# A change to a kernel

A Trainium2 kernel in raw Bass. Each change is traced through the code before it is run; then its result is given, and at the end why.

## The inputs

From the reference program:

~~~python
kernel_name = 'mk_xattn_ffn_d1_seqx_r8_934b3d'
~~~

The reference program's inputs, by name, type and shape:

~~~text
x: float32 [64, 64, 128]
ctx_1024: float32 [64, 64, 128]
L0_xattn_Wq: float32 [128, 128]
L0_xattn_bq: float32 [128]
L0_xattn_Wk: float32 [128, 128]
L0_xattn_bk: float32 [128]
L0_xattn_Wv: float32 [128, 128]
L0_xattn_bv: float32 [128]
L0_xattn_Wo: float32 [128, 128]
L0_xattn_bo: float32 [128]
L0_ffn_shared_w1: float32 [256, 128]
L0_ffn_shared_w2: float32 [128, 256]
L0_ffn_expert_w1: float32 [8, 256, 128]
L0_ffn_expert_w2: float32 [8, 128, 256]
L0_ffn_router_w: float32 [8, 128]
L0_ffn_ln_gamma: float32 [128]
L0_ffn_ln_beta: float32 [128]
~~~

## The kernel

This version passes the check below. Parts that the changes do not touch are left out, as marked.

~~~python
from contextlib import ExitStack
import concourse.bass as bass
from concourse import mybir
ALU = mybir.AluOpType
ACT = mybir.ActivationFunctionType
X = mybir.AxisListType.X
F32 = mybir.dt.float32
F16 = mybir.dt.float16
BF16 = mybir.dt.bfloat16
I32 = mybir.dt.int32
P = 128
D = 128
S = 64
HEADS, HD = 16, 8
QUADS = HEADS // 4
TILE = 128
CH = 256
NB = CH // S
EXPERTS = 8
FE = 256
BLOCKS = EXPERTS + 1
LN_EPS = 1e-5
VW = HD + 1
LNE = 4.1588830833596715
ROW = 2 * D + 4
GATE, TOKEN = 2 * D, 2 * D + 1
def block_program(nc, x, ctx_in, Wq, bq, Wk, bk, Wv, bv, Wo, bo, sw1, sw2, ew1, ew2, rw, gamma, beta, out):
    TOKENS = x.shape[0]
    NCH = TOKENS // CH
    NT = TOKENS // TILE
    SLOTS = -(-((TOKENS + EXPERTS * (TILE - 1)) // TILE) // 8) * 8
    STEPS = SLOTS // 2
    NOWHERE = float(2 * TOKENS)
    SCALE = float(HD) ** -0.5
    W_LOADS = 21
    qk_dram = nc.dram_tensor("qk_terms", (NCH, 2, 4, 4, 32, CH), F16).ap()
    by_expert = nc.dram_tensor("rows_by_expert", (EXPERTS * TOKENS, ROW), F32).ap()
    with ExitStack() as stack:
        def sb(name, shape, dt=F32):
            return stack.enter_context(nc.sbuf_tensor(name, shape, dt))
        def sem(name):
            return stack.enter_context(nc.semaphore(name))
        ident = sb("ident", [P, P])
        identb = sb("identb", [P, P], BF16)
        identh = sb("identh", [P, P], F16)
# ... lines 46 to 69 left out
        t2 = sb("t2", [P, BLOCKS, 2, D], F16)
        zeros = sb("zeros", [P, ROW])
        lne = sb("lne", [P, 1])
        x_in = sb("x_in", [P, 2, 2, D])
# ... lines 74 to 80 left out
        xn = sb("xn", [P, 2, 2, D])
        xcT = sb("xcT", [P, 2, 4, TILE])
        qk_hl = sb("qk_hl", [P, 2, 2, CH], F16)
        q_t = sb("q_t", [P, 2, QUADS, CH], F16)
# ... lines 85 to 101 left out
        nmr2 = sb("nmr2", [P, 2])
        rows = sb("rows", [P, 2, 2, ROW])
        hT32 = sb("hT32", [P, CH])
        top = sb("top", [P, 2])
# ... lines 106 to 118 left out
        before = sb("before", [P, P], BF16)
# ... lines 120 to 138 left out
        sl_start = sb("sl_start", [P, SLOTS])
        sl_n = sb("sl_n", [P, SLOTS])
        sl_j = sb("sl_j", [P, SLOTS])
        sl_last = sb("sl_last", [P, SLOTS])
        sl_off = sb("sl_off", [P, SLOTS])
        sl_row = sb("sl_row", [P, SLOTS])
        sl_v1 = sb("sl_v1", [P, SLOTS])
        sl_v2 = sb("sl_v2", [P, SLOTS])
        valid = sb("valid", [P, SLOTS])
        sl_ec = sb("sl_ec", [P, SLOTS])
        sl_base = sb("sl_base", [P, SLOTS])
        tab = sb("tab", [1, 2, SLOTS], I32)
        in_rows = sb("in_rows", [P, 4, 2, ROW])
        h32 = sb("h32", [P, 2, CH])
        h_hi = sb("h_hi", [P, 2, CH], F16)
        h_lo = sb("h_lo", [P, 2, CH], F16)
        g32 = sb("g32", [P, 2, 2, 2, CH])
        g_hi = sb("g_hi", [P, 2, 2, 2, CH], F16)
        g_lo = sb("g_lo", [P, 2, 2, 2, CH], F16)
        sh_out = sb("sh_out", [P, 2, 2, D])
        ex_out = sb("ex_out", [P, 2, 2, D])
        o_sum = sb("o_sum", [P, 2, D])
        o_rows = sb("o_rows", [P, 2, 2, D])
        o_idx_f = sb("o_idx_f", [P, 2])
        o_idx = sb("o_idx", [P, 2, 2], I32)
        banks = [stack.enter_context(nc.psum_tensor(f"bank{i}", [P, 512], F32)) for i in range(8)]
        A = banks[0:2]
        ST = banks[2:4]
        AV = banks[4]
        M0, M1, M2 = banks[5:8]
        XT = (banks[0], banks[7])
        F1 = ((banks[1], banks[2]), (banks[3], banks[4]))
        YY = (banks[5], banks[6])
        w_loaded = sem("w_loaded")
        ffn_w_loaded = sem("ffn_w_loaded")
        xc_loaded = [sem("xc_loaded0"), sem("xc_loaded1")]
        res_loaded = [sem("res_loaded0"), sem("res_loaded1")]
        terms_stored = sem("terms_stored")
        terms_loaded = [sem("terms_loaded0"), sem("terms_loaded1")]
        region_cleared = sem("region_cleared")
        scattered = [sem("scattered0"), sem("scattered1")]
        rows_loaded = [sem(f"rows_loaded{m}") for m in range(4)]
        out_stored = [sem("out_stored0"), sem("out_stored1")]
        consts = sem("consts")
        vconsts = sem("vconsts")
        w_turned = sem("w_turned")
        w_kept = sem("w_kept")
        bv_proj = sem("bv_proj")
        bo_ready = sem("bo_ready")
        signs = sem("signs")
        t_turned = sem("t_turned")
        t_kept = sem("t_kept")
        stats_done = sem("stats_done")
        xn_ready = sem("xn_ready")
# ... lines 193 to 236 left out
        o_chain = sem("o_chain")
        pchain = sem("pchain")
        counts_done = sem("counts_done")
        tab_done = sem("tab_done")
        h_turned = sem("h_turned")
        h32_done = sem("h32_done")
        h_done = sem("h_done")
# ... lines 244 to 248 left out
        sum_done = sem("sum_done")
        o_done = sem("o_done")
        EARLY, LATE = (3, NCH - 5), NCH + 2
        def chunks(eng, body):
            for c in range(EARLY[0]):
                body(c, c % 2, c)
            with eng.Fori(EARLY[0], EARLY[1] - 1, 2) as c:
                body(c, 1, EARLY[0])
                body(c + 1, 0, EARLY[0] + 1)
            for c in range(EARLY[1], LATE):
                body(c, c % 2, c)
        def twos(c, r, shift):
            return (c + (shift + 2 - (r + shift) % 2)) * 8
        def carry_waits(eng):
            eng.sem_inc(carried, 1)
        def v_sums(hp):
            return M1[64 * hp:64 * hp + 64, 0:CH].rearrange("p (bq pp d) -> p bq pp d", pp=2, d=HD)
        def v_part(t, r, hp, lo=0, hi=HD):
            return t[64 * hp:64 * hp + 64, r].rearrange("p b (q hp) pp d -> p hp (b q) pp d", hp=2)[:, hp, :, :, lo:hi]
        def has(j):
            return 0 <= j < NCH
        def steps(eng, body):
            for u in range(4):
                body(u, u % 4, u)
            with eng.Fori(4, STEPS - 7, 4) as u:
                for m in range(4):
                    body(u + m, m, 4 + m)
            for u in range(STEPS - 4, STEPS):
                body(u, u % 4, u)
        def fours(u, m):
            return (u + (4 - m)) * 8
        block = stack.enter_context(nc.Block())
        x_v = x.rearrange("(c t p) d -> c p t d", p=P, t=2)
        c_v = ctx_in.rearrange("(c t p) d -> c p t d", p=P, t=2)
        @block.sync
        def _(sp):
            def load_xc(c, r):
                sp.dma_start(x_in[:, r], x_v[c]).then_inc(xc_loaded[r], 16)
                sp.dma_start(c_in[:, r], c_v[c]).then_inc(xc_loaded[r], 16)
            load_xc(0, 0)
            for i, w in enumerate((Wq, Wk, Wv)):
                sp.dma_start(w_in[:, i, :], w).then_inc(w_loaded, 16)
            for p in range(2):
                sp.dma_start(w_in[:, 3, 64 * p:64 * p + 64].rearrange("o (q r) -> o q r", q=QUADS),
                             Wo.rearrange("o (q p r) -> o p q r", q=QUADS, p=2)[:, p]).then_inc(w_loaded, 16)
            sp.dma_start(rw_in[:, :], rw).then_inc(w_loaded, 16)
            with nc.allow_non_contiguous_dma(reason="512 bytes of biases"):
                for i, b in enumerate((bq, bk)):
                    for m in range(4):
# ... lines 298 to 312 left out
            for e in range(EXPERTS):
                sp.dma_start(by_expert[e * TOKENS:e * TOKENS + TILE], zeros[:, :]).then_inc(region_cleared, 16)
            def store_terms(c):
                sp.wait_ge(qk_lo_done, (c + 1) * 2)
                for qk in range(2):
                    for t in range(4):
                        part = t % 2 if qk == 0 else t // 2
                        sp.dma_start(qk_dram[c, qk, :, t], qk_hl[:, qk, part, :]).then_inc(terms_stored, 16)
            def load_terms(c, r, used):
                sp.wait_ge(terms_stored, (c + 1) * 128)
                carry_waits(sp)
                if used:
                    sp.wait_ge(st_done, (c - 1) * 4)
                sp.dma_start(q_t[:, r], qk_dram[c, 0].rearrange("m t (d q) n -> (m t d) q n", q=QUADS)).then_inc(terms_loaded[r], 16)
                for m in range(4):
                    sp.dma_start(k_t[32 * m:32 * m + 32, r, :, :, m, :].rearrange("p q b s -> p (q b) s"),
                                 qk_dram[c, 1, m].rearrange("t (d q) (b s) -> (t d) (q b) s", q=QUADS, s=S)).then_inc(terms_loaded[r], 16)
            def load_res(c, r, used):
                if used:
                    sp.wait_ge(x2_done, c - 1)
                sp.dma_start(x_res[:, r], x_v[c]).then_inc(res_loaded[r], 16)
# ... lines 334 to 340 left out
            store_terms(1)
            def body(c, r, k):
                if has(k + 1):
                    load_terms(c + 1, 1 - r, k + 1 >= 2)
                if has(k):
                    load_res(c, r, k >= 2)
                if has(k + 2):
                    if has(k + 4):
                        sp.wait_ge(xc_turned, c + 3)
                        load_xc(c + 4, r)
                    store_terms(c + 2)
            chunks(sp, body)
            sp.wait_ge(tab_done, 1)
            sp.wait_ge(scattered[0], NCH * 16)
            sp.wait_ge(scattered[1], NCH * 16)
            def body(u, m, k):
                if k >= 4:
                    sp.wait_ge(o_done, u - 3)
                    carry_waits(sp)
                for i in range(2):
                    row = sp.value_load(tab[0:1, 0, bass.ds(u * 2 + i, 1)], min_val=0, max_val=EXPERTS * TOKENS - TILE)
                    sp.dma_start(in_rows[:, m, i, :], by_expert[bass.ds(row, TILE), :]).then_inc(rows_loaded[m], 16)
            steps(sp, body)
            for r in range(2):
                sp.wait_ge(out_stored[r], STEPS * 16)
        @block.gpsimd
        def _(pool):
            n = [0]
            def then(ins):
                n[0] += 1
                ins.then_inc(pchain, 1)
                pool.wait_ge(pchain, n[0])
            nc.gpsimd.memset(minus_half[:, :], -0.5)
            nc.gpsimd.memset(ones_b[:, :], 1.0)
# ... lines 375 to 385 left out
            iotas = ((rank8[:, :], [[-1, EXPERTS]], EXPERTS, 0), (region8[:, :], [[TOKENS, EXPERTS]], 0, 0),
                     (iota8[:, :], [[1, EXPERTS]], 0, 0), (token_no[:, :], [[TILE, 2]], 0, 1),
                     (thr[:], [[0, EXPERTS], [TILE, NT]], 0, 0), (slot_no[:, :], [[1, SLOTS]], 0, 0),
                     (part_no[:, :], [[0, 1]], 0, 1))
            for o, pat, base, cm in iotas:
# ... lines 391 to 396 left out
            def normalise(c, r, k):
                pool.wait_ge(stats_done, c + 1)
                if k >= 2:
                    pool.wait_ge(xc_turned, c - 1)
                ins = nc.gpsimd.tensor_tensor(rstd[:, r], veps[:, r], minus_half[:, :], ALU.pow)
                ins.then_inc(xn_ready, 1)
                pool.wait_ge(xn_ready, c * 3 + 1)
                carry_waits(pool)
                for i in range(2):
                    nc.gpsimd.tensor_scalar(xn[:, r, i, :], x_in[:, r, i, :], mv[:, r, i, 0:1], rstd[:, r, i:i + 1],
                                            ALU.subtract, ALU.mult).then_inc(xn_ready, 1)
            for c in range(3):
                normalise(c, c % 2, c)
            pool.wait_ge(bo_ready, 1)
            pool.wait_ge(region_cleared, EXPERTS * 16)
            def e_low(T, i, k):
                pool.wait_ge(e32_done, T * 2 + 2)
                if k >= 2:
                    pool.wait_ge(av_done, T - 1)
                hi, lo = (t[:, i, 1].rearrange("p a b c -> p (a b c)") for t in (e_hi, e_lo))
                nc.gpsimd.tensor_tensor(lo, e32[:, 1].rearrange("p a b c -> p (a b c)"), hi,
                                        ALU.subtract).then_inc(e_lo_done[1], 1)
            def body(c, r, k):
                if has(k):
                    e_low(c * 2, 0, 2 * k)
                if has(k + 3):
                    normalise(c + 3, 1 - r, k + 3)
                if has(k - 1):
                    pool.wait_ge(res_loaded[1 - r], twos(c, r, -1))
                    nc.gpsimd.tensor_tensor(x_res[:, 1 - r], x_res[:, 1 - r], b_row[:, :].unsqueeze(1).to_broadcast([P, 2, D]),
                                            ALU.add).then_inc(res_ready, 1)
                if has(k):
                    e_low(c * 2 + 1, 1, 2 * k + 1)
                if has(k - 1):
                    pool.wait_ge(stats2_done, c)
                    if k >= 2:
                        pool.wait_ge(n2_done, (c - 1) * 2)
                    nc.gpsimd.tensor_tensor(rstd2[:, :], w2var[:, :], minus_half[:, :], ALU.pow).then_inc(rstd2_done, 1)
                    pool.wait_ge(rstd2_done, c * 2 - 1)
                    nc.gpsimd.tensor_tensor(nmr2[:, :], negmean2[:, :], rstd2[:, :], ALU.mult).then_inc(rstd2_done, 1)
                if has(k - 2):
                    pool.wait_ge(dest_done, c - 1)
                    pool.wait_ge(row_done, c - 1)
                    carry_waits(pool)
                    for i in range(2):
                        nc.gpsimd.indirect_dma_start(by_expert, bass.IndirectOffsetOnAxis(ap=dest[:, r, i:i + 1], axis=0),
                                                     rows[:, r, i, :], None).then_inc(scattered[r], 16)
            chunks(pool, body)
            def add_and_store(u, m, k):
                r = m % 2
                pool.wait_ge(parts_done, u + 1)
                if k >= 1:
                    pool.wait_ge(o_done, u)
                nc.gpsimd.tensor_tensor(o_sum[:], sh_out[:, r], ex_out[:, r], ALU.add).then_inc(sum_done, 1)
                pool.wait_ge(sum_done, u + 1)
                if k >= 2:
                    pool.wait_ge(out_stored[r], twos(u, r, -2) * 2)
                nc.gpsimd.tensor_tensor(o_rows[:, r], o_sum[:], in_rows[:, m, :, D:2 * D], ALU.add).then_inc(o_done, 1)
                pool.wait_ge(o_done, u + 1)
                carry_waits(pool)
                for i in range(2):
                    nc.gpsimd.indirect_dma_start(out, bass.IndirectOffsetOnAxis(ap=o_idx[:, r, i:i + 1], axis=0),
                                                 o_rows[:, r, i, :], None, bounds_check=TOKENS - 1,
                                                 oob_is_err=False).then_inc(out_stored[r], 16)
            steps(pool, add_and_store)
        @block.tensor
        def _(pe):
            mm, tr = nc.tensor.matmul, nc.tensor.transpose
            pe.wait_ge(w_loaded, W_LOADS * 16)
            pe.wait_ge(consts, 1)
            for i in range(3):
                tr(A[0][:, i * P:(i + 1) * P], w_in[:, i, :], ident[:, :])
            tr(A[0][:, 3 * P:3 * P + EXPERTS], rw_in[:, :], ident[0:EXPERTS, 0:EXPERTS])
            for p in range(2):
                last = tr(A[1][0:64, p * P:(p + 1) * P], w_in[:, 3, 64 * p:64 * p + 64], ident[:, :])
            last.then_inc(w_turned, 1)
            def turn_xc(c, r, k):
                pe.wait_ge(xn_ready, (c + 1) * 3)
                pe.wait_ge(xc_loaded[r], twos(c, r, 0) * 2)
                if k >= 4:
                    pe.wait_ge(x2_done, c - 3)
                for i in range(2):
                    tr(M0[:, i * P:(i + 1) * P], xn[:, r, i, :], ident[:, :])
                for i in range(2):
                    last = tr(M0[:, (2 + i) * P:(3 + i) * P], c_in[:, r, i, :], ident[:, :])
                last.then_inc(xc_turned, 1)
            def proj_q(c, r):
                pe.wait_ge(xcT_ready, c + 1)
                mm(M0[:, 0:CH], wT[:, 0, :], xcT[:, r, 0:2, :], start=True, stop=True).then_inc(q_proj, 1)
            def proj_k(c, r, before_it):
                before_it()
                mm(M1[:, 0:CH], wT[:, 1, :], xcT[:, r, 2:4, :], start=True, stop=True).then_inc(k_proj, 1)
            def proj_v(c, r, before_it):
                before_it()
                for b in range(NB):
                    src = xcT[:, r, 2 + b // 2, (b % 2) * S:(b % 2 + 1) * S]
                    for hp in range(2):
                        last = mm(M1[64 * hp:64 * hp + 64, b * 64:(b + 1) * 64], src, wT[:, 2, 64 * hp:64 * hp + 64], start=True, stop=True,
                                  skip_group_check=True)
                last.then_inc(v_proj, 1)
            def scores_a(T, r, i, k):
                if i == 0:
                    pe.wait_ge(terms_loaded[r], k)
                for hh in range(2):
                    if T is not None:
                        pe.wait_ge(max_done, T * 2 - 1 + hh)
                    for b in range(2):
                        for q in (2 * hh, 2 * hh + 1):
                            t0 = i * TILE + b * S
                            last = mm(A[hh][b * S:(b + 1) * S, (q % 2) * 256:(q % 2 + 1) * 256],
                                      q_t[:, r, q, t0:t0 + S], k_t[:, r, q, 2 * i + b].rearrange("p m s -> p (m s)"), start=True, stop=True,
                                      skip_group_check=True)
                    last.then_inc(a_done, 1)
            def turn_negmax(T, i, before_it):
                pe.wait_ge(max_done, T * 2 + 2)
                before_it()
                tr(M2[:, :].bitcast(BF16)[:, 0:P], negmax[:, i, :], identb[:, :]).then_inc(negmax_turned, 1)
            def scores_st(T, r, i, k):
                pe.wait_ge(negmaxT_ready, T + 1)
                for hh in range(2):
                    if k >= 1:
                        pe.wait_ge(e32_done, T * 2 - 1 + hh)
                    for pr in range(4):
# ... lines 520 to 523 left out
                        for b in range(2):
                            t0 = i * TILE + b * S
                            last = mm(ST[hh][:, pr * 128 + b * S:pr * 128 + (b + 1) * S],
                                      k_t[:, r, q, 2 * i + b, m:m + 2, :].rearrange("p m s -> p (m s)"), q_t[:, r, q, t0:t0 + S],
# ... lines 528 to 543 left out
            def turn_attn(c, r, before_it):
                pe.wait_ge(attn_done, (c + 1) * 4)
                before_it()
                carry_waits(pe)
                for b in range(NB):
                    last = tr(M1[0:64, b * P:(b + 1) * P], attn[:, r, b].rearrange("p a b -> p (a b)"), ident[:, :])
                last.then_inc(attn_turned, 1)
            def proj_o(c, before_it):
                pe.wait_ge(attnT_ready, c + 1)
                before_it()
                for i in range(2):
                    for p in range(2):
                        last = mm(M0[:, i * P:(i + 1) * P], attnT[:, p, 2 * i:2 * i + 2, :].rearrange("p a b -> p (a b)"), woT[:, p, :],
                                  start=(p == 0), stop=(p == 1))
                last.then_inc(y_done, 1)
            def turn_n2(c, r, before_it):
                pe.wait_ge(n2_done, (c + 1) * 2)
                before_it()
                for i in range(2):
                    last = tr(M1[:, i * P:(i + 1) * P], rows[:, r, i, 0:D], ident[:, :])
                last.then_inc(n2_turned, 1)
            def route(c, before_it):
                pe.wait_ge(hT_ready, c + 1)
                before_it()
                for i in range(2):
                    last = mm(M2[:, i * EXPERTS:(i + 1) * EXPERTS], hT32[:, i * TILE:(i + 1) * TILE], rwT[:, :],
                              start=True, stop=True)
                last.then_inc(logits_done, 1)
            def count(c, k, before_it):
                pe.wait_ge(onehot_done, c + 1)
                if k >= 3:
                    pe.wait_ge(seen_done, c)
                before_it()
                mm(M2[:, 0:EXPERTS], before[:, :], onehot_b[:, 0, :], start=True, stop=False)
                mm(M2[:, 0:EXPERTS], ones_b[:, :], seen[:, :], start=False, stop=True)
                mm(M2[:, EXPERTS:2 * EXPERTS], before[:, :], onehot_b[:, 1, :], start=True, stop=False)
                mm(M2[:, EXPERTS:2 * EXPERTS], ones_b[:, :], onehot_b[:, 0, :], start=False, stop=False)
                mm(M2[:, EXPERTS:2 * EXPERTS], ones_b[:, :], seen[:, :], start=False, stop=True).then_inc(pos_done, 1)
# ... lines 582 to 595 left out
            turn_negmax(0, 0, nothing)
            def body(c, r, k):
                if has(k):
                    scores_st(c * 2, r, 0, k)
                    scores_a(c * 2 + 1, r, 1, None)
                if has(k + 2):
                    if k < 2:
                        pe.wait_ge(qk_lo_done, (c + 2) * 2 - 1)
                    turn_xc(c + 2, r, k + 2)
                if has(k):
                    turn_negmax(c * 2 + 1, 1, lambda: pe.wait_ge(dest_done, c - 2) if has(k - 3)
                                else pe.wait_ge(negmaxT_ready, c * 2 + 1))
                if has(k - 2):
                    turn_n2(c - 2, r, lambda: pe.wait_ge(attnT_ready, c - 1))
                if has(k + 2):
                    proj_q(c + 2, r)
                if has(k - 1):
                    attend(c * 2 - 1, 1 - r, 1, k - 1 + 1)
                if has(k + 2):
                    proj_k(c + 2, r, lambda: pe.wait_ge(hT_ready, c - 1) if has(k - 2)
                           else pe.wait_ge(attnT_ready, c - 1) if k == 2
                           else pe.wait_ge(v_lo_done, (c + 1) * 2))
                if has(k):
                    scores_st(c * 2 + 1, r, 1, k + 1)
                if has(k - 2):
                    route(c - 2, lambda: pe.wait_ge(negmaxT_ready, c * 2 + 2) if has(k)
                          else pe.wait_ge(dest_done, c - 2))
                if has(k + 1):
                    proj_v(c + 1, 1 - r, lambda: pe.wait_ge(qk_lo_done, (c + 3) * 2) if has(k + 2)
                           else pe.wait_ge(hT_ready, c - 1))
                if has(k + 1):
                    scores_a(c * 2 + 2, 1 - r, 0, twos(c, r, 1) * 5)
                if has(k):
                    attend(c * 2, r, 0, k)
                if has(k - 1):
                    turn_attn(c - 1, 1 - r, lambda: pe.wait_ge(v_lo_done, (c + 2) * 2) if has(k + 1)
                              else pe.wait_ge(hT_ready, c - 1))
                if has(k + 1):
                    turn_negmax(c * 2 + 2, 0, lambda: pe.wait_ge(shifted_done, c - 1) if has(k - 2)
                                else pe.wait_ge(negmaxT_ready, c * 2 + 2))
                if has(k - 1):
                    proj_o(c - 1, lambda: pe.wait_ge(qk_lo_done, (c + 3) * 2 - 1) if has(k + 2)
                           else pe.wait_ge(x2_done, c - 1))
                if has(k - 2):
                    count(c - 2, k, lambda: pe.wait_ge(negmaxT_ready, c * 2 + 3) if has(k + 1)
                          else pe.wait_ge(shifted_done, c - 1))
            chunks(pe, body)
            pe.wait_ge(seen_done, NCH)
            pe.wait_ge(dest_done, NCH)
# ... lines 645 to 654 left out
                if n % 8 == 7 or n == 4 * BLOCKS - 1:
                    last.then_inc(t_turned, 1)
            pe.wait_ge(t_kept, 3)
            for e in range(BLOCKS):
                last = mm(places[e // 4][:, (e % 4) * D:(e % 4 + 1) * D], s2[:, e:e + 1].to_broadcast([P, P]), ident[:, :],
                          start=True, stop=True, skip_group_check=True)
            last.then_inc(t_turned, 1)
            pe.wait_ge(t_kept, 6)
            def experts_of(u):
                return [pe.value_load(tab[0:1, 1, bass.ds(u * 2 + i, 1)], min_val=0, max_val=EXPERTS - 1) for i in range(2)]
            def turn_h(u, m, k):
                r = m % 2
                pe.wait_ge(rows_loaded[m], fours(u, m))
                if k >= 2:
                    pe.wait_ge(h32_done, u - 1)
                for i in range(2):
                    last = tr(XT[r][:, i * TILE:(i + 1) * TILE], in_rows[:, m, i, 0:D], ident[:, :])
                last.then_inc(h_turned, 1)
            def layer1(u, r, k, experts):
                pe.wait_ge(h_done, u + 1)
                if k >= 2:
                    pe.wait_ge(g32_done, u - 1)
                for c in range(2):
                    for n, h in enumerate((h_hi, h_lo)):
                        mm(F1[r][0][:, c * CH:(c + 1) * CH], t1[:, 0, c, :], h[:, r, :], start=(n == 0), stop=(n == 1))
                for i, e in enumerate(experts):
                    for c in range(2):
                        for n, h in enumerate((h_hi, h_lo)):
                            last = mm(F1[r][1][:, c * CH + i * TILE:c * CH + (i + 1) * TILE],
                                      t1[:, bass.ds(e + 1, 1), c, :].rearrange("p a b -> p (a b)"),
                                      h[:, r, i * TILE:(i + 1) * TILE], start=(n == 0), stop=(n == 1))
                last.then_inc(f1_done, 1)
            def layer2(u, r, k, experts):
                pe.wait_ge(g_done, u + 1)
                if k >= 2:
                    pe.wait_ge(parts_done, u - 1)
                for i, e in enumerate(experts):
                    for w in range(2):
                        o = YY[r][:, (2 * w + i) * D:(2 * w + i + 1) * D]
                        for n in range(4):
                            c, g = n // 2, (g_hi, g_lo)[n % 2]
                            wt = t2[:, 0, c, :] if w == 0 else t2[:, bass.ds(e + 1, 1), c, :].rearrange("p a b -> p (a b)")
                            last = mm(o, g[:, r, w, c, i * TILE:(i + 1) * TILE], wt, start=(n == 0), stop=(n == 3))
                last.then_inc(f2_done, 1)
            def body(u, m, k):
                r = m % 2
                now = experts_of(u)
                last = experts_of(u - 1) if k >= 1 else None
                if k + 1 < STEPS:
                    turn_h(u + 1, (m + 1) % 4, k + 1)
                layer1(u, r, k, now)
                if k >= 1:
                    layer2(u - 1, 1 - r, k - 1, last)
            pe.wait_ge(tab_done, 1)
            turn_h(0, 0, 0)
            steps(pe, body)
            layer2(STEPS - 1, 1, STEPS - 1, experts_of(STEPS - 1))
        @block.scalar
        def _(act):
            fn = nc.scalar.activation
            act.wait_ge(w_turned, 1)
            for i in range(2):
# ... lines 717 to 724 left out
            def keep_xcT(c, r, k):
                act.wait_ge(xc_turned, c + 1)
                if k >= 2:
                    act.wait_ge(v_proj, c - 1)
                fn(xcT[:, r], M0[:, 0:512].rearrange("p (a b) -> p a b", a=4), ACT.Copy).then_inc(xcT_ready, 1)
            def q_hi(c, k):
                act.wait_ge(q_proj, c + 1)
                if k >= 1:
                    act.wait_ge(terms_stored, c * 128)
                fn(qk_hl[:, 0, 0, :], M0[:, 0:CH], ACT.Identity, bias=b_col[:, 0:1]).then_inc(qk_hi_done, 1)
            def k_hi(c):
                act.wait_ge(k_proj, c + 1)
                fn(qk_hl[:, 1, 0, :], M1[:, 0:CH], ACT.Identity, bias=b_col[:, 1:2]).then_inc(qk_hi_done, 1)
            def keep_v_hi(c, r, k):
                act.wait_ge(v_proj, c + 1)
                if k >= 2:
                    act.wait_ge(av_done, (c - 1) * 2)
                for hp in range(2):
                    fn(v_part(v_hi, r, hp), v_sums(hp), ACT.Copy).then_inc(v_hi_done, 1)
            def keep_negmaxT(T, i, k):
                act.wait_ge(negmax_turned, T + 1)
                if k >= 1:
                    act.wait_ge(st_done, (T - 1) * 2)
                fn(negmaxT[:, i, :], M2[:, :].bitcast(BF16)[:, 0:P], ACT.Copy).then_inc(negmaxT_ready, 1)
            def exponentials(T, i, k, hh):
                act.wait_ge(st_done, T * 2 + 1 + hh)
                if k >= 2:
                    act.wait_ge(av_done, T - 1)
                src = ST[hh][:, :].rearrange("p (a b c) -> p a b c", a=4, b=2)
                fn(e_hi[:, i, hh].rearrange("p b a c -> p a b c"), src, ACT.Exp, bias=lne_col, scale=SCALE).then_inc(e_hi_done, 1)
                if k >= 1:
                    act.wait_ge(e_lo_done[hh], T)
                fn(e32[:, hh].rearrange("p b a c -> p a b c"), src, ACT.Exp, bias=lne_col, scale=SCALE).then_inc(e32_done, 1)
            def keep_attnT(c):
                act.wait_ge(attn_turned, c + 1)
                fn(attnT[:].rearrange("p a b c -> p b a c"), M1[0:64, :].rearrange("p (b a c) -> p b a c", b=NB, a=2), ACT.Copy).then_inc(attnT_ready, 1)
            def keep_hT(c):
                act.wait_ge(n2_turned, c + 1)
                fn(hT32[:, :], M1[:, 0:CH], ACT.Identity, bias=ln_col[:, 1:2], scale=ln_col[:, 0:1]).then_inc(hT_ready, 1)
            def normalise2(c, r):
                act.wait_ge(rstd2_done, (c + 1) * 2)
                for i in range(2):
                    fn(rows[:, r, i, 0:D], rows[:, r, i, D:2 * D], ACT.Identity, bias=nmr2[:, i:i + 1],
                       scale=rstd2[:, i:i + 1]).then_inc(n2_done, 1)
# ... lines 769 to 775 left out
            keep_negmaxT(0, 0, 0)
            def body(c, r, k):
                if has(k):
                    exponentials(c * 2, 0, 2 * k, 0)
                if has(k - 2):
                    normalise2(c - 2, r)
                if has(k + 2):
                    keep_xcT(c + 2, r, k + 2)
                if has(k):
                    keep_negmaxT(c * 2 + 1, 1, k)
                    exponentials(c * 2, 0, 2 * k, 1)
                if has(k + 2):
                    q_hi(c + 2, k + 2)
                if has(k - 2):
                    keep_hT(c - 2)
                if has(k + 2):
                    k_hi(c + 2)
                if has(k):
                    exponentials(c * 2 + 1, 1, 2 * k + 1, 0)
                if has(k + 1):
                    keep_v_hi(c + 1, 1 - r, k + 1)
                if has(k):
                    exponentials(c * 2 + 1, 1, 2 * k + 1, 1)
                if has(k - 2):
                    act.wait_ge(shifted_done, c - 1)
                    fn(expo[:], shifted[:], ACT.Exp).then_inc(expo_done, 1)
                if has(k - 1):
                    keep_attnT(c - 1)
                if has(k + 1):
                    keep_negmaxT(c * 2 + 2, 0, k + 1)
            chunks(act, body)
            flat = [t1[:].rearrange("p e c f -> p (e c) f"), t2[:].rearrange("p e c f -> p (e c) f")]
            places = [A[0], A[1], ST[0], ST[1], AV]
# ... lines 809 to 823 left out
            def keep_h(u, r, k):
                act.wait_ge(h_turned, u + 1)
                if k >= 2:
                    act.wait_ge(h_done, u - 1)
                fn(h32[:, r, :], XT[r][:, 0:CH], ACT.Identity, bias=ln_col[:, 1:2], scale=ln_col[:, 0:1]).then_inc(h32_done, 1)
            def silus(u, r, k, experts):
                act.wait_ge(f1_done, u + 1)
                if k >= 2:
                    act.wait_ge(g_done, u - 1)
                    act.wait_ge(f2_done, u - 1)
                for to in (g_hi, g32):
                    for c in range(2):
                        fn(to[:, r, 0, c, :], F1[r][0][:, c * CH:(c + 1) * CH], ACT.Silu, scale=s1[:, c:c + 1])
                    for i, e in enumerate(experts):
                        for c in range(2):
                            last = fn(to[:, r, 1, c, i * TILE:(i + 1) * TILE], F1[r][1][:, c * CH + i * TILE:c * CH + (i + 1) * TILE],
                                      ACT.Silu, scale=s1[:, bass.ds(e * 2 + (2 + c), 1)])
                last.then_inc(g32_done, 1)
            def body(u, m, k):
                r = m % 2
                experts = [act.value_load(tab[0:1, 1, bass.ds(u * 2 + i, 1)], min_val=0, max_val=EXPERTS - 1) for i in range(2)]
                if k + 1 < STEPS:
                    keep_h(u + 1, 1 - r, k + 1)
                silus(u, r, k, experts)
# ... lines 848 to 851 left out
        def _(dve):
            n = [0]
            v = nc.vector
            def then(ins):
                n[0] += 1
                ins.then_inc(chain, 1)
                dve.wait_ge(chain, n[0])
# ... lines 859 to 870 left out
            def x_moments(c, r, k):
                dve.wait_ge(xc_loaded[r], twos(c, r, 0) * 2)
                for i in range(2):
                    v.bn_stats(stats[:, i, :], x_in[:, r, i, :]).then_inc(st_chain, 1)
            def x_aggregate(c, r, k):
                if k >= 2:
                    dve.wait_ge(xn_ready, (c - 1) * 3)
                for i in range(2):
                    dve.wait_ge(st_chain, c * 4 + 1 + i)
                    carry_waits(dve)
                    v.bn_aggr(mv[:, r, i, :], stats[:, i, :]).then_inc(st_chain, 1)
            def x_eps(c, r):
                dve.wait_ge(st_chain, c * 4 + 4)
                v.tensor_scalar(veps[:, r], mv[:, r, :, 1], LN_EPS, None, ALU.add).then_inc(stats_done, 1)
            def x_stats(c, r, k):
                x_moments(c, r, k)
                x_aggregate(c, r, k)
                x_eps(c, r)
            def qk_lo(c):
                for i, bank in enumerate((M0, M1)):
                    dve.wait_ge(qk_hi_done, c * 2 + 1 + i)
                    v.scalar_tensor_tensor(qk_hl[:, i, 1, :], bank[:, 0:CH], b_col[:, i:i + 1], qk_hl[:, i, 0, :],
                                           ALU.add, ALU.subtract).then_inc(qk_lo_done, 1)
            def v_low(c, r, hp):
                dve.wait_ge(v_hi_done, c * 2 + 1 + hp)
                v.tensor_tensor(v_part(v_lo, r, hp), v_sums(hp), v_part(v_hi, r, hp), ALU.subtract).then_inc(v_lo_done, 1)
            def maxima(T, i, k, hh):
                dve.wait_ge(a_done, T * 2 + 1 + hh)
                if k >= 1:
                    dve.wait_ge(negmax_turned, T - 1)
                v.tensor_reduce(negmax[:, i, 8 * hh:8 * hh + 8], A[hh][:, :].rearrange("p (a b) -> p a b", b=S),
                                X, ALU.max, negate=True).then_inc(max_done, 1)
            def e_low(T, i, k):
                dve.wait_ge(e32_done, T * 2 + 1)
                if k >= 2:
                    dve.wait_ge(av_done, T - 1)
                hi, lo = (t[:, i, 0].rearrange("p a b c -> p (a b c)") for t in (e_hi, e_lo))
                v.tensor_tensor(lo, e32[:, 0].rearrange("p a b c -> p (a b c)"), hi, ALU.subtract).then_inc(e_lo_done[0], 1)
            av = AV[:, :].rearrange("p (b x) -> p b x", b=2)[:, :, 0:16 * VW].rearrange("p b (h pp d) -> p b h pp d", pp=2, d=VW)
            def denominators(T):
                dve.wait_ge(av_done, T + 1)
                for pp in range(2):
                    ps = slice(64 * pp, 64 * pp + 64)
                    v.reciprocal(rden[ps], av[ps, :, :, pp, HD]).then_inc(rden_done, 1)
            def divide(T, r, i):
                for pp in range(2):
                    ps = slice(64 * pp, 64 * pp + 64)
                    dve.wait_ge(rden_done, T * 2 + 1 + pp)
                    v.tensor_tensor(attn[ps, r, 2 * i:2 * i + 2], av[ps, :, :, pp, 0:HD],
                                    rden[ps].unsqueeze(3).to_broadcast([64, 2, 8, HD]), ALU.mult).then_inc(attn_done, 1)
            def residual(c, r, k):
                dve.wait_ge(y_done, c + 1)
                dve.wait_ge(res_ready, c + 1)
                if k >= 2:
                    dve.wait_ge(scattered[r], twos(c, r, -2) * 2)
                v.tensor_tensor(rows[:, r, :, D:2 * D], M0[:, 0:CH].rearrange("p (a b) -> p a b", a=2), x_res[:, r],
                                ALU.add).then_inc(x2_done, 1)
            def moments2(c, r):
                dve.wait_ge(x2_done, c + 1)
                for i in range(2):
                    v.bn_stats(stats2[:, i, :], rows[:, r, i, D:2 * D]).then_inc(st2_chain, 1)
            def aggregate2(c, k):
                if k >= 1:
                    dve.wait_ge(rstd2_done, c * 2)
                for i in range(2):
                    dve.wait_ge(st2_chain, c * 4 + 1 + i)
                    carry_waits(dve)
                    v.bn_aggr(mv2[:, i, :], stats2[:, i, :]).then_inc(st2_chain, 1)
            def variance2(c):
                dve.wait_ge(st2_chain, c * 4 + 4)
                v.tensor_scalar(negmean2[:, :], mv2[:, :, 0], -1.0, None, ALU.mult)
                v.tensor_scalar(w2var[:, :], mv2[:, :, 1], 1.0 + LN_EPS, LN_EPS * LN_EPS, ALU.mult, ALU.add).then_inc(stats2_done, 1)
            lg = M2[:, 0:2 * EXPERTS].rearrange("p (a b) -> p a b", a=2)
            wide = lambda a: a.unsqueeze(2).to_broadcast([P, 2, EXPERTS])
            def pick_top(c):
                dve.wait_ge(logits_done, c + 1)
                v.tensor_reduce(top[:, :], lg, X, ALU.max).then_inc(pick_chain, 1)
            def pick_shift(c, k):
                dve.wait_ge(pick_chain, c * 4 + 1)
                if k >= 1:
                    dve.wait_ge(expo_done, c)
                v.tensor_tensor(shifted[:], lg, wide(top[:, :]), ALU.subtract).then_inc(shifted_done, 1)
            def pick_rank(c):
                dve.wait_ge(shifted_done, c + 1)
                v.scalar_tensor_tensor(is_top[:], shifted[:], 0.0, rank8[:, :].unsqueeze(1).to_broadcast([P, 2, EXPERTS]),
                                       ALU.is_equal, ALU.mult).then_inc(pick_chain, 1)
            def pick_first(c):
                dve.wait_ge(pick_chain, c * 4 + 2)
                v.tensor_reduce(first[:, :], is_top[:], X, ALU.max).then_inc(pick_chain, 1)
            def pick_onehot(c):
                dve.wait_ge(pick_chain, c * 4 + 3)
                v.tensor_tensor(onehot[:], is_top[:], wide(first[:, :]), ALU.is_equal).then_inc(pick_chain, 1)
            def keep_onehot(c):
                dve.wait_ge(pick_chain, c * 4 + 4)
                v.tensor_copy(onehot_b[:], onehot[:]).then_inc(onehot_done, 1)
            def gate_sum(c):
                dve.wait_ge(expo_done, c + 1)
                if not isinstance(c, int) or c > 0:
                    dve.wait_ge(gate_chain, c * 2)
                v.tensor_reduce(expsum[:, :], expo[:], X, ALU.add).then_inc(gate_chain, 1)
            def gate_and_token(c, r):
                dve.wait_ge(gate_chain, c * 2 + 1)
                v.reciprocal(rows[:, r, :, GATE], expsum[:, :])
                v.tensor_copy(rows[:, r, :, TOKEN], token_no[:, :]).then_inc(row_done, 1)
            def next_tokens(c):
                dve.wait_ge(row_done, c + 1)
                v.tensor_scalar(token_no[:, :], token_no[:, :], float(CH), None, ALU.add).then_inc(gate_chain, 1)
            def place_base(c):
                dve.wait_ge(pos_done, c + 1)
                v.tensor_tensor(pos8[:], M2[:, 0:2 * EXPERTS].rearrange("p (a b) -> p a b", a=2),
                                region8[:, :].unsqueeze(1).to_broadcast([P, 2, EXPERTS]), ALU.add).then_inc(place_chain, 1)
            def place_pick(c):
                dve.wait_ge(place_chain, c * 3 + 1)
                v.tensor_tensor(pos8m[:], pos8[:], onehot[:], ALU.mult).then_inc(place_chain, 1)
                v.tensor_tensor(seen2[:, :], seen[:, :], onehot_b[:, 0, :], ALU.add).then_inc(place_chain, 1)
            def place_rows(c, r):
                dve.wait_ge(place_chain, c * 3 + 2)
                with nc.allow_low_precision(reason="whole numbers below 2 ** 24"):
                    v.tensor_reduce(dest[:, r, :], pos8m[:], X, ALU.add).then_inc(dest_done, 1)
                dve.wait_ge(place_chain, c * 3 + 3)
                v.tensor_tensor(seen[:, :], seen2[:, :], onehot_b[:, 1, :], ALU.add).then_inc(seen_done, 1)
# ... lines 992 to 1021 left out
            v.engine_nop().then_inc(signs, 1)
            def body(c, r, k):
                now, last, routed, ahead, ahead3 = has(k), has(k - 1), has(k - 2), has(k + 1), has(k + 3)
                if ahead3:
# ... lines 1026 to 1083 left out
                if routed:
                    gate_and_token(c - 2, r)
                    place_rows(c - 2, r)
                    next_tokens(c - 2)
            chunks(dve, body)
            row8 = lambda a: a.unsqueeze(1).to_broadcast([P, SLOTS, EXPERTS])
            col8 = lambda a: a.unsqueeze(2).to_broadcast([P, SLOTS, EXPERTS])
# ... lines 1091 to 1103 left out
            then(v.tensor_reduce(sl_n[:, :], sl_m2[:], X, ALU.add))
            v.tensor_scalar(sl_last[:, :], sl_n[:, :], -float(TILE), 0.0, ALU.add, ALU.max)
            then(v.tensor_tensor(sl_j[:, :], slot_no[:, :], sl_start[:, :], ALU.subtract))
            then(v.tensor_scalar(sl_j[:, :], sl_j[:, :], float(TILE), None, ALU.mult))
            then(v.tensor_tensor(sl_off[:, :], sl_j[:, :], sl_last[:, :], ALU.min))
            v.tensor_scalar(sl_ec[:, :], sl_e[:, :], float(EXPERTS - 1), None, ALU.min)
# ... lines 1110 to 1116 left out
            def split_h(u, r, k):
                dve.wait_ge(h32_done, u + 1)
                if k >= 2:
                    dve.wait_ge(f1_done, u - 1)
                v.tensor_copy(h_hi[:, r, :], h32[:, r, :]).then_inc(h_chain, 1)
                dve.wait_ge(h_chain, u + 1)
                v.tensor_tensor(h_lo[:, r, :], h32[:, r, :], h_hi[:, r, :], ALU.subtract).then_inc(h_done, 1)
            def low_g(u, r, k):
                dve.wait_ge(g32_done, u + 1)
                if k >= 2:
                    dve.wait_ge(f2_done, u - 1)
                src, hi, lo = (t[:, r].rearrange("p a b c -> p (a b c)") for t in (g32, g_hi, g_lo))
                v.tensor_tensor(lo, src, hi, ALU.subtract).then_inc(g_done, 1)
            def scale_sums(u, m, k, experts):
                r = m % 2
                dve.wait_ge(f2_done, u + 1)
                dve.wait_ge(rows_loaded[m], fours(u, m))
                if k >= 1:
                    dve.wait_ge(parts_done, u)
                if k >= 2:
                    dve.wait_ge(sum_done, u - 1)
                    dve.wait_ge(out_stored[r], twos(u, r, -2) * 2)
                v.scalar_tensor_tensor(o_idx_f[:, :], in_rows[:, m, :, TOKEN], -NOWHERE, valid[:, bass.ds(u * 2, 2)],
                                       ALU.add, ALU.mult).then_inc(o_chain, 1)
                v.tensor_tensor(sh_out[:, r], YY[r][:, 0:2 * D].rearrange("p (a b) -> p a b", a=2),
                                s2_row[:, 0, :].unsqueeze(1).to_broadcast([P, 2, D]), ALU.mult)
                for i, e in enumerate(experts):
                    v.scalar_tensor_tensor(ex_out[:, r, i, :], YY[r][:, (2 + i) * D:(3 + i) * D], in_rows[:, m, i, GATE:GATE + 1],
                                           s2_row[:, bass.ds(e + 1, 1), :].rearrange("p a b -> p (a b)"), ALU.mult, ALU.mult)
                dve.wait_ge(o_chain, u + 1)
                v.tensor_scalar(o_idx[:, r, :], o_idx_f[:, :], NOWHERE, None, ALU.add).then_inc(parts_done, 1)
            def experts_of(u):
                return [dve.value_load(tab[0:1, 1, bass.ds(u * 2 + i, 1)], min_val=0, max_val=EXPERTS - 1) for i in range(2)]
            def body(u, m, k):
                r = m % 2
                experts = experts_of(u - 1) if k >= 1 else None
                if k + 1 < STEPS:
                    split_h(u + 1, 1 - r, k + 1)
                low_g(u, r, k)
                if k >= 1:
                    scale_sums(u - 1, (m + 3) % 4, k - 1, experts)
            dve.wait_ge(t_kept, 6)
            dve.wait_ge(tab_done, 1)
            split_h(0, 0, 0)
            steps(dve, body)
            scale_sums(STEPS - 1, 3, STEPS - 1, experts_of(STEPS - 1))
_INS = ["x", "ctx_1024", "L0_xattn_Wq", "L0_xattn_bq", "L0_xattn_Wk", "L0_xattn_bk", "L0_xattn_Wv", "L0_xattn_bv",
        "L0_xattn_Wo", "L0_xattn_bo", "L0_ffn_shared_w1", "L0_ffn_shared_w2", "L0_ffn_expert_w1", "L0_ffn_expert_w2",
        "L0_ffn_router_w", "L0_ffn_ln_gamma", "L0_ffn_ln_beta"]
def kernel(**inputs):
    import numpy as np
    import concourse.bacc as bacc
    from concourse.bass_utils import run_bass_kernel_spmd
    nc = bacc.Bacc("TRN2", target_bir_lowering=False, num_devices=1)
    arrays, args = {}, []
    for name in _INS:
        a = np.ascontiguousarray(inputs[name])
        if name in ("x", "ctx_1024"):
# ... lines 1175 to 1177 left out
        args.append(nc.dram_tensor("in_" + name, a.shape, mybir.dt.from_np(a.dtype), kind="ExternalInput").ap())
    args.append(nc.dram_tensor("out", arrays["in_x"].shape, F32, kind="ExternalOutput").ap())
    block_program(nc, *args)
    r = run_bass_kernel_spmd(nc, [arrays], core_ids=[0])
    return r.results[0]["out"].reshape(shape)
~~~

## The check

Each version is built for the chip and then run in the instruction-level simulator with its race detector on. The run must end, and the outputs must be finite and agree with the reference within bounds. A version can fail by a data race, a semaphore race, a deadlock, NaN or inf, wrong values, a read of memory that it has not written, or a refusal by the build. The simulator fills memory that was never written with NaN and refuses most reads of bytes that still belong to an earlier tile.

## Change 1, to the kernel above

~~~diff
--- before.py
+++ after.py
@@ -30,6 +30,8 @@
     NT = TOKENS // TILE
     SLOTS = -(-((TOKENS + EXPERTS * (TILE - 1)) // TILE) // 8) * 8
     STEPS = SLOTS // 2
+    ROWBUFS = 6
+    assert (STEPS - 8) % ROWBUFS == 0
     NOWHERE = float(2 * TOKENS)
     SCALE = float(HD) ** -0.5
     W_LOADS = 21
@@ -148,7 +150,7 @@
         sl_ec = sb("sl_ec", [P, SLOTS])
         sl_base = sb("sl_base", [P, SLOTS])
         tab = sb("tab", [1, 2, SLOTS], I32)
-        in_rows = sb("in_rows", [P, 4, 2, ROW])
+        in_rows = sb("in_rows", [P, ROWBUFS, 2, ROW])
         h32 = sb("h32", [P, 2, CH])
         h_hi = sb("h_hi", [P, 2, CH], F16)
         h_lo = sb("h_lo", [P, 2, CH], F16)
@@ -177,7 +179,7 @@
         terms_loaded = [sem("terms_loaded0"), sem("terms_loaded1")]
         region_cleared = sem("region_cleared")
         scattered = [sem("scattered0"), sem("scattered1")]
-        rows_loaded = [sem(f"rows_loaded{m}") for m in range(4)]
+        rows_loaded = [sem("rows_loaded0"), sem("rows_loaded1")]
         out_stored = [sem("out_stored0"), sem("out_stored1")]
         consts = sem("consts")
         vconsts = sem("vconsts")
@@ -269,14 +271,12 @@
             return 0 <= j < NCH
         def steps(eng, body):
             for u in range(4):
-                body(u, u % 4, u)
-            with eng.Fori(4, STEPS - 7, 4) as u:
-                for m in range(4):
-                    body(u + m, m, 4 + m)
+                body(u, u % ROWBUFS, u)
+            with eng.Fori(4, STEPS - 4 - (ROWBUFS - 1), ROWBUFS) as u:
+                for j in range(ROWBUFS):
+                    body(u + j, (4 + j) % ROWBUFS, 4 + j)
             for u in range(STEPS - 4, STEPS):
-                body(u, u % 4, u)
-        def fours(u, m):
-            return (u + (4 - m)) * 8
+                body(u, u % ROWBUFS, u)
         block = stack.enter_context(nc.Block())
         x_v = x.rearrange("(c t p) d -> c p t d", p=P, t=2)
         c_v = ctx_in.rearrange("(c t p) d -> c p t d", p=P, t=2)
@@ -354,12 +354,15 @@
             sp.wait_ge(scattered[0], NCH * 16)
             sp.wait_ge(scattered[1], NCH * 16)
             def body(u, m, k):
-                if k >= 4:
-                    sp.wait_ge(o_done, u - 3)
+                if k >= 2:
+                    sp.wait_ge(h_turned, u - 1)
                     carry_waits(sp)
+                if k >= ROWBUFS:
+                    sp.wait_ge(o_done, u - (ROWBUFS - 1))
+                    carry_waits(sp)
                 for i in range(2):
                     row = sp.value_load(tab[0:1, 0, bass.ds(u * 2 + i, 1)], min_val=0, max_val=EXPERTS * TOKENS - TILE)
-                    sp.dma_start(in_rows[:, m, i, :], by_expert[bass.ds(row, TILE), :]).then_inc(rows_loaded[m], 16)
+                    sp.dma_start(in_rows[:, m, i, :], by_expert[bass.ds(row, TILE), :]).then_inc(rows_loaded[m % 2], 16)
             steps(sp, body)
             for r in range(2):
                 sp.wait_ge(out_stored[r], STEPS * 16)
@@ -664,7 +667,7 @@
                 return [pe.value_load(tab[0:1, 1, bass.ds(u * 2 + i, 1)], min_val=0, max_val=EXPERTS - 1) for i in range(2)]
             def turn_h(u, m, k):
                 r = m % 2
-                pe.wait_ge(rows_loaded[m], fours(u, m))
+                pe.wait_ge(rows_loaded[m % 2], twos(u, m % 2, 0) * 2)
                 if k >= 2:
                     pe.wait_ge(h32_done, u - 1)
                 for i in range(2):
@@ -701,7 +704,7 @@
                 now = experts_of(u)
                 last = experts_of(u - 1) if k >= 1 else None
                 if k + 1 < STEPS:
-                    turn_h(u + 1, (m + 1) % 4, k + 1)
+                    turn_h(u + 1, (m + 1) % ROWBUFS, k + 1)
                 layer1(u, r, k, now)
                 if k >= 1:
                     layer2(u - 1, 1 - r, k - 1, last)
@@ -1130,7 +1133,7 @@
             def scale_sums(u, m, k, experts):
                 r = m % 2
                 dve.wait_ge(f2_done, u + 1)
-                dve.wait_ge(rows_loaded[m], fours(u, m))
+                dve.wait_ge(rows_loaded[m % 2], twos(u, m % 2, 0) * 2)
                 if k >= 1:
                     dve.wait_ge(parts_done, u)
                 if k >= 2:
@@ -1154,12 +1157,12 @@
                     split_h(u + 1, 1 - r, k + 1)
                 low_g(u, r, k)
                 if k >= 1:
-                    scale_sums(u - 1, (m + 3) % 4, k - 1, experts)
+                    scale_sums(u - 1, (m + ROWBUFS - 1) % ROWBUFS, k - 1, experts)
             dve.wait_ge(t_kept, 6)
             dve.wait_ge(tab_done, 1)
             split_h(0, 0, 0)
             steps(dve, body)
-            scale_sums(STEPS - 1, 3, STEPS - 1, experts_of(STEPS - 1))
+            scale_sums(STEPS - 1, (STEPS - 1) % ROWBUFS, STEPS - 1, experts_of(STEPS - 1))
 _INS = ["x", "ctx_1024", "L0_xattn_Wq", "L0_xattn_bq", "L0_xattn_Wk", "L0_xattn_bk", "L0_xattn_Wv", "L0_xattn_bv",
         "L0_xattn_Wo", "L0_xattn_bo", "L0_ffn_shared_w1", "L0_ffn_shared_w2", "L0_ffn_expert_w1", "L0_ffn_expert_w2",
         "L0_ffn_router_w", "L0_ffn_ln_gamma", "L0_ffn_ln_beta"]
~~~

### Trace

1. The hunks, in order:
 - Constants: `ROWBUFS = 6` and an assert on `STEPS`.
 - `in_rows`: the ring grows from 4 to 6 slots.
 - `rows_loaded`: four semaphores become two.
 - `steps`: prologue u = 0..3, a `Fori` of six bodies with slot `(4 + j) % ROWBUFS` and `k = 4 + j`, then a tail of four. `fours` is removed.
 - Sync body: a new wait on `h_turned` at `k >= 2`. The wait on `o_done` moves from `k >= 4` with value u-3 to `k >= ROWBUFS` with value u-5. Increments go to `rows_loaded[m % 2]`.
 - `turn_h` and `scale_sums`: the wait becomes `rows_loaded[m % 2]` at `twos(u, m % 2, 0) * 2`.
 - Index arithmetic modulo 6 in the tensor and vector bodies, and in the final `scale_sums`.

2. Loop coverage and the assert. `SLOTS` is a multiple of 8. For 4096 tokens it is (4096 + 1016) / 128 = 39.9, so 40, and `STEPS` is 20. Then (20 - 8) % 6 = 0. For 16384 tokens `SLOTS` is 136, `STEPS` 68, and 60 % 6 = 0. The printed shape of `x`, [64, 64, 128], gives 4096 tokens. With `STEPS` = 20 the loop is `Fori(4, 11, 6)`: trips begin at 4 and 10 and cover u = 4..15, and the tail covers 16..19. No step is dropped or repeated. A single-trip or empty loop would need `STEPS` of 14 or 8. The first is not a multiple of 4. The second means at most 1032 tokens, so `NCH` of 4 or less, for which `EARLY = (3, NCH - 5)` makes no sense. So there are at least two trips.

3. Slot numbers. At u = 4 + 6n + j the slot is (4 + j) % 6, which equals u % 6. Trip 1 gives slots 4, 5, 0, 1, 2, 3, and trip 2 (u = 10..15) gives the same. Since 6 is even, m % 2 equals u % 2, so `XT[r]`, `YY[r]` and `sh_out[:, r]` keep their parity. The tensor engine passes `(m + 1) % ROWBUFS` for u+1, and the vector engine `(m + ROWBUFS - 1) % ROWBUFS` for u-1. The last call uses 19 % 6 = 1, where the tail's load at u = 19 wrote. All agree.

4. Semaphore values. `twos(u, r, 0)` is (u + 2 - r) * 8. At u = 0: 16, doubled 32. At u = 1: 32. At u = 2: 64. At u = 10: 192, which is six steps of 32 on the even semaphore. Each step adds two DMAs of 16, so the counts match.

5. Can two steps' DMAs on one semaphore mix? The Trainium skill's DMA page warns that two in-flight DMAs sharing a semaphore can meet a threshold early. The load of u waits `h_turned` >= u-1, so `turn_h(u-2)` has completed, and it had waited for the full count of u-2. Hence u-2's increments all landed before u's begin. The two DMAs within one step are both needed, and the threshold is their total. The vector wait for u may see u+2's increments already arriving, but u's value was reached before u+2 was issued, so only u's increments can meet it. Mixing is excluded.

6. Can the new `h_turned` wait lock up? For u = 2 it needs `turn_h(0)`, which needs only u = 0's rows. For u = 6 it needs `turn_h(4)`. `o_done` >= 1 at u = 6 needs step 0 finished, which depends on rows no later than 2 or so. No cycle appears.

7. Slot reuse: who must finish before a slot is overwritten? The readers of `in_rows[:, m]` are:
 - `turn_h(u)`, for the first D columns;
 - `scale_sums(u)`, for `TOKEN` and `GATE`;
 - `add_and_store(u)` on Pool, `in_rows[:, m, :, D:2 * D]`, which increments `o_done` to u+1.
 Loading u overwrites step u-6, so `o_done` >= u-5 is the right value.

8. Is that wait emitted for every u >= 6? The guard is `if k >= ROWBUFS:`, and k is a Python number, fixed when the body is built. In the `Fori` it is `4 + j`, so 4, 5, 6, 7, 8, 9.
 - Trip 1: u = 4, 5 have k = 4, 5 and no wait, correct since slots 4 and 5 are fresh. u = 6..9 wait for `o_done` >= 1..4.
 - Trip 2: u = 10 has k = 4 and no `o_done` wait. u = 11 has k = 5 and none. u = 12..15 wait for 7..10.
 - Tail: k = 16..19, all wait.
 Before the change the guard was `k >= 4`, true for every loop body. Now the load at u = 10 into slot 4 lacks the wait for `o_done` >= 5, and u = 11 into slot 5 lacks `o_done` >= 6.

9. Does another chain order step 4's reads before the load at u = 10? The last `o_done` wait on sync is at u = 9, value 4: `add_and_store(3)` only. The new wait is `h_turned` >= 9, so `turn_h(8)`, which sits at the head of tensor body 7. Before it come `layer1(6)` and `layer2(5)`. `layer2(5)` waits `g_done` >= 6 and `parts_done` >= 4. The first is `low_g(5)`, which on the vector engine precedes `scale_sums(4)` in body 5. The second covers only `scale_sums(3)`. `layer1(6)` waits `h_done` >= 7, from `split_h(6)`, also ahead of `scale_sums(4)`. `turn_h(8)` itself waits `h32_done` >= 7, from `keep_h(6)` in scalar body 5, and rows 8, whose load waited only `o_done` >= 3. The first tensor wait implying `scale_sums(4)` is `parts_done` >= 5 in `layer2(6)`, after `turn_h(8)`. Even `scale_sums(4)` is therefore not ordered, nor is Pool's `add_and_store(4)`.

10. So the DMA writes at u = 10 into `in_rows[:, 4, ...]` are unordered with the vector reads of `TOKEN` and `GATE` and with Pool's read of D..2D for step 4. The same holds for u = 11 against step 5 in slot 5. The pair recurs on every later trip.

11. Remaining places. `in_rows` grows from 8320 to 12480 bytes per partition, small; the total cannot be formed with declarations left out. The DMA shapes and operands are unchanged. `carry_waits` follows both new waits.

12. Weighing. Coverage, slots, thresholds and the shared semaphores hold. The reuse guard fails at the first two bodies of every trip after the first, and no other wait closes it. Wrong values could follow if timing let the write land first, but the missing order exists on every schedule, so a race report is expected. The forecast is a data race on `in_rows`.

Verdict before the run: it fails with a data race (chance of passing: 4 in 100).

### Result

The version failed with a data race.

~~~text
RaceCondition: Single-core race (core 0)
WRITE(in_rows) without proper synchronization with prior op READ(in_rows) which is DVE instruction #863, but this WRITE is only synchronized with DVE instructions through #862. The current op is SDMA packets on HWDGE queue of SP (qSPDynamicHW) engines 0,1,2,3,4,5,6,7,8,9,10,11,12,13,14,15 (#308 on engine 0).
Prior Instruction I-8849 : DVE TensorScalarPtr out=[dt.float32@o_idx_f_set:[[2, 128], [1, 2]]] in=[dt.float32@in_rows_set+2337:[[3120, 128], [260, 2]], -8192, dt.float32@valid_set:R[DVE_tmp_8852][[40, 128], [1, 2]]] op0=AluOpType.add reverse0=False op1=AluOpType.mult reverse1=False apply_transpose=False is_tensor_scalar_addr=False is_scalar_tensor_tensor=True is_tensor_tensor_scan=False negate_second_output=False  update:S[o_chain]++1
Current Instruction I-591 :  SP DMACopy out=[dt.float32@in_rows_set+2080:[[3120, 128], [1, 260]], R64[SP_bcreg0_lo:SP_bcreg0_hi]] in=[dt.float32@rows_by_expert_set:R[SP_tmp_589][[260, 128], [1, 260]], R64[SP_bcreg0_lo:SP_bcreg0_hi]] queue=qSPDynamicHW mode=Copy oob_is_err=True cce_op=AluOpType.bypass single_packet=False ant_dge_precooked=True  update:S[rows_loaded0]+=16
~~~

## Trying a fix

Step 8 found it: 2080 is slot 4, written through `rows_loaded0`; 2337 is its `TOKEN` column, read by DVE #863 with `o_chain`, while the write has only #862. Every loop body needs the `o_done` wait; starting the loop at `ROWBUFS` supplies it without negative thresholds.

~~~diff
--- before.py
+++ after.py
@@ -271,10 +271,10 @@
             return 0 <= j < NCH
         def steps(eng, body):
-            for u in range(4):
+            for u in range(ROWBUFS):
                 body(u, u % ROWBUFS, u)
-            with eng.Fori(4, STEPS - 4 - (ROWBUFS - 1), ROWBUFS) as u:
+            with eng.Fori(ROWBUFS, STEPS - 2 - (ROWBUFS - 1), ROWBUFS) as u:
                 for j in range(ROWBUFS):
-                    body(u + j, (4 + j) % ROWBUFS, 4 + j)
-            for u in range(STEPS - 4, STEPS):
+                    body(u + j, j, ROWBUFS + j)
+            for u in range(STEPS - 2, STEPS):
                 body(u, u % ROWBUFS, u)
         block = stack.enter_context(nc.Block())
~~~

Loop bodies now have k from 6 to 11, so every load from u = 6 on waits for `o_done` >= u-5, as slot reuse needs. For `STEPS` = 20 the trips start at 6 and 12 and the tail covers 18 and 19; the assert still gives whole trips. Slots keep u % 6, and the unrolled body count stays 14. The remaining risk is a second race on the shared `rows_loaded` semaphores, or left-out scalar lines; both look unlikely. Chance of passing: 91 in 100.

The patched version passed the check.

The run confirms that no race is left at slots 4 and 5 and that the shared `rows_loaded` counts hold; the patched version was not run on a chip. The patch cures the fault: six slots and two semaphores stay, and no order beyond slot reuse is added.

## Why change 1 failed

A DMA into a reused slot whose last reader is a compute instruction of another engine needs a wait that covers that reader; that follows from the message and the code. A guard on the build-time k is emitted or left out once for all trips of a body, so it must hold wherever any trip reuses a slot. The passing kernel had that: its guard `k >= 4` held in every loop body. On a chip nothing orders the write after those reads either, so token, gate or residual data could be overwritten (not run).

The trace in hindsight. Step 8 decided it, with step 9 ruling out every other ordering chain. One false number, harmless: step 2 says `STEPS` of 8 "means at most 1032 tokens". The code floors before rounding up, so 1159 tokens still give `SLOTS` = 16; in whole chunks that is 1024, so `NCH` is still at most 4. Step 9 also errs, harmlessly, in calling `parts_done` >= 5 in `layer2(6)` the first tensor wait implying `scale_sums(4)`: `layer1(7)`, just before it, waits `h_done` >= 8 from `split_h(7)`, which follows `scale_sums(4)` on the vector engine. That wait too comes after `turn_h(8)`, so the conclusion stands. The message confirms the size: -8192 gives 4096 tokens, and `valid` has 40 slots, so `STEPS` is 20. The unordered Pool read in step 9 and the u = 11 pair are not named by the message; both follow from the same missing wait, and the patched version supplies it for both.

To carry over. When a ring is deepened in a loop whose step counter k is a build-time number that starts again on each trip, check that every guard like `k >= ROWBUFS` is still true for all bodies of later trips. If it is not, look for another wait that covers the last reader of the slot.
